# A change to a kernel

A Trainium2 kernel in raw Bass for eight cores. Each change is traced through the code before it is run; then its result is given, and at the end why.

## The reference

~~~python
import numpy as np
import jax
import jax.numpy as jnp
def _softmax(x, axis=-1):
    return jax.nn.softmax(x, axis=axis)
def _gelu(x):
    return jax.nn.gelu(x, approximate=True)
def _silu(x):
    return jax.nn.silu(x)
def _sigmoid(x):
    return jax.nn.sigmoid(x)
def _layernorm(x, axis=-1, eps=1e-5):
    m = jnp.mean(x, axis=axis, keepdims=True)
    v = jnp.var(x, axis=axis, keepdims=True)
    return (x - m) / jnp.sqrt(v + eps)
def _scatter_add(tgt, idx, src, axis=0):
    return tgt.at[idx].add(src)
def _segment_sum(src, seg, n):
    return jax.ops.segment_sum(src, seg, n)
kernel_name = 'mk_rec_standalone_d1_rec_55a00e'
def setup_inputs(seed: int = 0):
    np.random.seed(seed)
    _w = jnp.asarray
    def _rec_inputs():
        import jax
        import jax.numpy as jnp
        _rk = jax.random.key(seed)
        r_emb_inputs = 7.22013e-05 + 1.00017 * jax.random.normal(jax.random.fold_in(_rk, 1), (4096, 16, 256), jnp.float32)
        return r_emb_inputs
    r_emb_inputs = _rec_inputs()
    def _L0_rec_setup():
        import jax, jax.numpy as jnp
        import numpy as np
        NUM_FIELDS = 16
        EMBED = 256
        BATCH = 2048
        NUM_PAIRS = NUM_FIELDS * (NUM_FIELDS - 1) // 2
        key = jax.random.key(seed)
        k1, k2, k3 = jax.random.split(key, 3)
        emb_inputs = jax.random.normal(k1, (BATCH, NUM_FIELDS, EMBED), dtype=jnp.float32)
        bound = 1.0 / np.sqrt(NUM_PAIRS)
        weight = jax.random.uniform(k2, (NUM_PAIRS, EMBED, EMBED), dtype=jnp.float32, minval=-bound, maxval=bound)
        bias = jax.random.uniform(k3, (NUM_PAIRS, EMBED), dtype=jnp.float32, minval=-bound, maxval=bound)
        return {'emb_inputs': emb_inputs, 'weight': weight, 'bias': bias}
    _L0_rec_all = _L0_rec_setup()
    _L0_rec_in = {k: v for k, v in _L0_rec_all.items() if k in ('weight', 'bias', )}
    del _L0_rec_all
    return {
        "r_emb_inputs": r_emb_inputs,
        "L0_rec_weight": _L0_rec_in["weight"],
        "L0_rec_bias": _L0_rec_in["bias"],
    }
def reference(r_emb_inputs, L0_rec_weight, L0_rec_bias):
    import jax
    import jax.numpy as jnp
    def _L0_rec_ref(emb_inputs, weight, bias):
        import jax, jax.numpy as jnp
        import numpy as np
        NUM_FIELDS = 16
        EMBED = 256
        BATCH = 2048
        NUM_PAIRS = NUM_FIELDS * (NUM_FIELDS - 1) // 2
        row_idx, col_idx = np.triu_indices(NUM_FIELDS, k=1)
        p = emb_inputs[:, row_idx]
        q = emb_inputs[:, col_idx]
        out = jnp.einsum('bpe,pef->bpf', p, weight) * q + bias
        return out
    y = _L0_rec_ref(r_emb_inputs, L0_rec_weight, L0_rec_bias)
    return y
_drawn_inputs = setup_inputs
def setup_inputs(seed=0):
    import zlib
    import numpy as np
    out = dict(_drawn_inputs(seed))
    spreads = {}
    factors = {}
    for name, (base, spread) in spreads.items():
        noise = np.random.default_rng([zlib.crc32(name.encode()), seed]).standard_normal(out[name].shape)
        drawn = base * np.exp(spread * noise) if base else spread * noise
        out[name] = jnp.asarray(drawn.astype(out[name].dtype))
    for name, factor in factors.items():
        out[name] = (out[name] * factor).astype(out[name].dtype)
    return out
~~~

## The kernel

This version passes the check below.

~~~python
from contextlib import ExitStack
import concourse.bass as bass
from concourse import mybir
from concourse.alu_op_type import AluOpType as ALU
F32 = mybir.dt.float32
F32R = mybir.dt.float32r
BF16 = mybir.dt.bfloat16
ACT_IDENTITY = mybir.ActivationFunctionType.Identity
CORES = 8
P = 128
BATCH, FIELDS, EMBED = 4096, 16, 256
ROWS = BATCH // CORES
HALVES = EMBED // P
ALL = slice(0, HALVES)
ALL_ROWS = slice(0, ROWS)
PAIRS = [(i, j) for i in range(FIELDS) for j in range(i + 1, FIELDS)]
HEAD_ROWS = 4
BLOCK_ROWS = 7
WALK = [(i, j) for i in range(HEAD_ROWS) for j in range(i + 1, HEAD_ROWS)]
WALK += [(i, j) for j in range(HEAD_ROWS, FIELDS) for i in range(min(j, BLOCK_ROWS))]
WALK += [(i, j) for i in range(BLOCK_ROWS, FIELDS) for j in range(i + 1, FIELDS)]
N = len(WALK)
OUT_INDEX = [PAIRS.index(pair) for pair in WALK]
FIRST_AS_ROW = [min(n for n, (i, _) in enumerate(WALK) if i == row) for row in range(FIELDS - 1)]
FIRST_USE = [min(n for n, pair in enumerate(WALK) if field in pair) for field in range(FIELDS)]
DUO = 2
RAW_SLOTS = 8
WEIGHT_SLOTS = 6
SPLIT_SLOTS = 8
PSUM_SLOTS = 4
PRODUCT_SLOTS = 3
RESULT_SLOTS = 6
assert N % DUO == RAW_SLOTS % DUO == WEIGHT_SLOTS % DUO == 0
HEAD = RAW_SLOTS
W_PIECES = [(0, 1, slice(k, k + 1)) for k in range(HALVES)] + [(n, n + 1, ALL) for n in range(1, HEAD)]
HEAD_PIECES = len(W_PIECES)
W_PIECES += [(n, n + DUO, ALL) for n in range(HEAD, N, DUO)]
W_PIECES_DONE = [max(m for m, (a, b, _) in enumerate(W_PIECES) if a <= n < b) + 1 for n in range(N)]
DUO_SEMS = RAW_SLOTS // DUO
SPLIT_LEAD = 4
VECTOR_PIECES = sum(first < SPLIT_LEAD for first, _, _ in W_PIECES)
FIRST_LOADS = [(False, 1), (False, 2), (True, 1), (False, 3), (False, 4), (True, 2), (False, 5)]
SECOND_LOADS = [(True, 3), (False, 6), (False, 7)]
W_LOADS = [(first - 1, False, m) for m, (first, _, _) in enumerate(W_PIECES) if first >= HEAD]
X_LOADS = [(min(FIRST_USE[j] + 1, FIRST_AS_ROW[j] - 1 if j < FIELDS - 1 else N), True, j)
           for j in range(HEAD_ROWS, FIELDS)]
LOADS = sorted(W_LOADS + X_LOADS)
LOAD_LEAD = 9
LAST = N - 1
UNITS = [(n, ALL, ALL_ROWS) for n in range(LAST - 1)]
UNITS += [(LAST - 1, slice(h, h + 1), ALL_ROWS) for h in range(HALVES)] + [(LAST, slice(0, 1), ALL_ROWS)]
CHUNKS = [(LAST, slice(1, 2), slice(r, r + ROWS // 2)) for r in range(0, ROWS, ROWS // 2)]
ALL_UNITS = UNITS + CHUNKS
CHUNK_SLOTS = [u % RESULT_SLOTS for u in range(len(UNITS), len(ALL_UNITS))]
WARM_UP = 19
WARM_COLUMNS = 256
def w_splits(n):
    return [m for m, (first, _, _) in enumerate(W_PIECES)
            if (0 < first < SPLIT_LEAD if n is None else first - SPLIT_LEAD == n)]
def x_splits(n):
    return [row for row in range(1, FIELDS - 1)
            if (FIRST_AS_ROW[row] < SPLIT_LEAD if n is None else FIRST_AS_ROW[row] - SPLIT_LEAD == n)]
def w_at(piece, slots):
    first, end, k = piece
    return slice(first % slots, first % slots + end - first), k
def stores_into(slot, units):
    return sum(u % RESULT_SLOTS == slot for u in range(units))
def bilinear_interactions(nc, x_first, x, w_first, w_head, weight, bias, out):
    with ExitStack() as ctx:
        def sb(name, shape, dt):
            return ctx.enter_context(nc.sbuf_tensor(name, shape, dt))
        def sem(name):
            return ctx.enter_context(nc.semaphore(name))
        w_raw = sb("w_raw", [P, RAW_SLOTS, HALVES, EMBED], F32)
        w_hi = sb("w_hi", [P, WEIGHT_SLOTS, HALVES, EMBED], F32R)
        w_lo = sb("w_lo", [P, WEIGHT_SLOTS, HALVES, EMBED], F32R)
        x_raw = sb("x_raw", [P, FIELDS, HALVES, ROWS], F32)
        x_hi = sb("x_hi", [P, SPLIT_SLOTS, HALVES, ROWS], F32R)
        x_lo = sb("x_lo", [P, SPLIT_SLOTS, HALVES, ROWS], F32R)
        product = sb("product", [P, PRODUCT_SLOTS, HALVES, ROWS], F32)
        result = sb("result", [P, RESULT_SLOTS, HALVES, ROWS], F32)
        chunk_product = sb("chunk_product", [P, len(CHUNKS), ROWS // 2], F32)
        bias_sb = sb("bias_sb", [P, N, HALVES], F32)
        table = sb("table", [P, 1], F32)
        xw = ctx.enter_context(nc.psum_tensor("xw", [P, PSUM_SLOTS, HALVES, ROWS], F32))
        head_w_loaded = [sem(f"head_w_loaded{m}") for m in range(HEAD_PIECES)]
        duo_loaded = [sem(f"duo_loaded{s}") for s in range(DUO_SEMS)]
        first_field_loaded = [sem(f"first_field_loaded{k}") for k in range(HALVES)]
        x_loaded = [sem(f"x_loaded{field}") for field in range(1, FIELDS)]
        bias_loaded = sem("bias_loaded")
        w_hi_made = sem("w_hi_made")
        vector_w_split = sem("vector_w_split")
        w_split = sem("w_split")
        first_x_hi_made = sem("first_x_hi_made")
        first_x_split = sem("first_x_split")
        head_x_hi_made = sem("head_x_hi_made")
        x_hi_made = sem("x_hi_made")
        x_split = sem("x_split")
        summed = sem("summed")
        multiplied = sem("multiplied")
        biased = sem("biased")
        chunk_multiplied = sem("chunk_multiplied")
        chunk_biased = sem("chunk_biased")
        stored = [sem(f"stored{s}") for s in range(RESULT_SLOTS)]
        ones = nc.const_aps.tensor(1.0, [P, WARM_COLUMNS], BF16)
        block = ctx.enter_context(nc.Block())
        def wait_w_split(engine, n):
            if W_PIECES_DONE[n] <= VECTOR_PIECES:
                engine.wait_ge(vector_w_split, W_PIECES_DONE[n])
            else:
                engine.wait_ge(w_split, W_PIECES_DONE[n] - VECTOR_PIECES)
        @block.sync
        def _(sp):
            def load_pair(n):
                sp.dma_start(w_raw[:, n], w_head[n - 1]).then_inc(head_w_loaded[n + HALVES - 1], 16)
            def load_duo(m):
                first, end, k = W_PIECES[m]
                duo = m - HEAD_PIECES
                wait_w_split(sp, end - 1 - RAW_SLOTS)
                slots, _ = w_at(W_PIECES[m], RAW_SLOTS)
                sp.dma_start(w_raw[:, slots], weight[duo]).then_inc(duo_loaded[duo % DUO_SEMS], 16)
            def load_field(field):
                sp.dma_start(x_raw[:, field], x[field - 1]).then_inc(x_loaded[field - 1], 16)
            def load(loads):
                for _, is_field, index in loads:
                    if is_field:
                        load_field(index)
                    else:
                        load_duo(index)
            def store(u):
                n, halves, rows = ALL_UNITS[u]
                slot = u % RESULT_SLOTS
                sp.dma_start(out[OUT_INDEX[n], :, halves, rows], result[:, slot, halves, rows]
                             ).then_inc(stored[slot], 16)
            for k in range(HALVES):
                sp.dma_start(x_raw[:, 0, k], x_first[k]).then_inc(first_field_loaded[k], 16)
            for is_field, index in FIRST_LOADS:
                load_field(index) if is_field else load_pair(index)
            sp.dma_start(bias_sb[:], bias).then_inc(bias_loaded, 16)
            for is_field, index in SECOND_LOADS:
                load_field(index) if is_field else load_pair(index)
            load(due for due in LOADS if due[0] < LOAD_LEAD)
            for u, (n, halves, _) in enumerate(UNITS):
                if halves.start == 0:
                    load(due for due in LOADS if due[0] == n + LOAD_LEAD)
                sp.wait_ge(biased, u + 1)
                store(u)
            sp.wait_ge(chunk_biased, 1)
            store(len(UNITS))
            late = [slot for slot in range(RESULT_SLOTS) if slot not in CHUNK_SLOTS] + CHUNK_SLOTS
            for slot in late:
                sp.wait_ge(stored[slot], 16 * stores_into(slot, len(ALL_UNITS)))
        @block.vector
        def _(dve):
            def make_w_hi(m):
                if m < HEAD_PIECES:
                    dve.wait_ge(head_w_loaded[m], 16)
                else:
                    duo = m - HEAD_PIECES
                    dve.wait_ge(duo_loaded[duo % DUO_SEMS], 16 * (duo // DUO_SEMS + 1))
                raw, k = w_at(W_PIECES[m], RAW_SLOTS)
                split, _ = w_at(W_PIECES[m], WEIGHT_SLOTS)
                nc.vector.tensor_copy(w_hi[:, split, k], w_raw[:, raw, k]).then_inc(w_hi_made, 1)
            def make_w_lo(m):
                dve.wait_ge(w_hi_made, m + 1)
                raw, k = w_at(W_PIECES[m], RAW_SLOTS)
                split, _ = w_at(W_PIECES[m], WEIGHT_SLOTS)
                nc.vector.tensor_tensor(w_lo[:, split, k], w_raw[:, raw, k], w_hi[:, split, k].bitcast(F32),
                                        ALU.subtract).then_inc(vector_w_split, 1)
            def make_first_x_lo(k):
                dve.wait_ge(first_x_hi_made, k + 1)
                nc.vector.tensor_tensor(x_lo[:, 0, k], x_raw[:, 0, k], x_hi[:, 0, k].bitcast(F32),
                                        ALU.subtract).then_inc(first_x_split, 1)
            def make_x_hi(row):
                dve.wait_ge(x_loaded[row - 1], 16)
                nc.vector.tensor_copy(x_hi[:, row % SPLIT_SLOTS], x_raw[:, row]).then_inc(x_hi_made, 1)
            def make_x_lo(row):
                slot = row % SPLIT_SLOTS
                if row < HEAD_ROWS:
                    dve.wait_ge(head_x_hi_made, row)
                else:
                    dve.wait_ge(x_hi_made, row - HEAD_ROWS + 1)
                nc.vector.tensor_tensor(x_lo[:, slot], x_raw[:, row], x_hi[:, slot].bitcast(F32),
                                        ALU.subtract).then_inc(x_split, 1)
            for k in range(HALVES):
                make_w_hi(k)
                make_w_lo(k)
                make_first_x_lo(k)
            for m in w_splits(None):
                make_w_hi(m)
                make_w_lo(m)
                if m == VECTOR_PIECES - 2:
                    for row in x_splits(None):
                        make_x_lo(row)
            for u, (n, halves, rows) in enumerate(UNITS):
                _, j = WALK[n]
                dve.wait_ge(summed, u + 1)
                if n == FIRST_USE[j]:
                    dve.wait_ge(x_loaded[j - 1], 16)
                if u >= PRODUCT_SLOTS:
                    dve.wait_ge(biased, u - PRODUCT_SLOTS + 1)
                nc.vector.tensor_tensor(product[:, u % PRODUCT_SLOTS, halves, rows],
                                        xw[:, u % PSUM_SLOTS, halves, rows],
                                        x_raw[:, j, halves, rows], ALU.mult).then_inc(multiplied, 1)
                if halves.start > 0:
                    continue
                for row in x_splits(n):
                    if row >= HEAD_ROWS:
                        make_x_hi(row)
                for m in w_splits(n):
                    make_w_hi(m)
                for row in x_splits(n):
                    make_x_lo(row)
            for c, (n, halves, rows) in enumerate(CHUNKS):
                u = len(UNITS) + c
                _, j = WALK[n]
                half = halves.start
                dve.wait_ge(summed, u + 1)
                nc.vector.tensor_tensor(chunk_product[:, c], xw[:, u % PSUM_SLOTS, half, rows],
                                        x_raw[:, j, half, rows], ALU.mult).then_inc(chunk_multiplied, 1)
                dve.wait_ge(chunk_multiplied, c + 1)
                if c == 0:
                    dve.wait_ge(bias_loaded, 16)
                dve.wait_ge(stored[CHUNK_SLOTS[c]], 16 * stores_into(CHUNK_SLOTS[c], u))
                nc.vector.tensor_scalar(result[:, CHUNK_SLOTS[c], half, rows], chunk_product[:, c],
                                        bias_sb[:, n, half:half + 1], None, ALU.add).then_inc(chunk_biased, 1)
        @block.gpsimd
        def _(pool):
            def make_w_lo(m):
                pool.wait_ge(w_hi_made, m + 1)
                raw, k = w_at(W_PIECES[m], RAW_SLOTS)
                split, _ = w_at(W_PIECES[m], WEIGHT_SLOTS)
                nc.gpsimd.tensor_tensor(w_lo[:, split, k], w_raw[:, raw, k], w_hi[:, split, k].bitcast(F32),
                                        ALU.subtract).then_inc(w_split, 1)
            for n in range(N):
                for m in w_splits(n):
                    make_w_lo(m)
        @block.tensor
        def _(pe):
            def products(u, half, k, terms, start, stop):
                n, _, rows = ALL_UNITS[u]
                f = slice(half * P, (half + 1) * P)
                row = WALK[n][0] % SPLIT_SLOTS
                for t, (w, xs) in enumerate(terms):
                    done = nc.tensor.matmul(xw[:, u % PSUM_SLOTS, half, rows],
                                            w[:, n % WEIGHT_SLOTS, k, f], xs[:, row, k, rows],
                                            start=start and t == 0, stop=stop and t == len(terms) - 1)
                return done
            for _ in range(WARM_UP):
                nc.tensor.matmul(xw[:, PSUM_SLOTS - 1, 0, 0:WARM_COLUMNS], ones[:, 0:P], ones,
                                 start=True, stop=True)
            for k in range(HALVES):
                first, last = k == 0, k == HALVES - 1
                pe.wait_ge(first_x_hi_made, k + 1)
                pe.wait_ge(w_hi_made, k + 1)
                for half in range(HALVES):
                    products(0, half, k, [(w_hi, x_hi)], first, False)
                pe.wait_ge(vector_w_split, k + 1)
                for half in range(HALVES):
                    products(0, half, k, [(w_lo, x_hi)], False, False)
                pe.wait_ge(first_x_split, k + 1)
                for half in range(HALVES):
                    done = products(0, half, k, [(w_hi, x_lo)], False, last)
            done.then_inc(summed, 1)
            for u, (n, halves, rows) in enumerate(ALL_UNITS[1:], 1):
                row = WALK[n][0]
                if row > 0 and n == FIRST_AS_ROW[row] and halves.start == 0:
                    pe.wait_ge(x_split, row)
                if halves.start == 0 and W_PIECES_DONE[n] != W_PIECES_DONE[n - 1]:
                    wait_w_split(pe, n)
                if u >= PSUM_SLOTS:
                    pe.wait_ge(multiplied, u - PSUM_SLOTS + 1)
                for half in range(halves.start, halves.stop):
                    for k in range(HALVES):
                        done = products(u, half, k, [(w_lo, x_hi), (w_hi, x_lo), (w_hi, x_hi)],
                                        k == 0, k == HALVES - 1)
                done.then_inc(summed, 1)
        @block.scalar
        def _(act):
            def make_x_hi(row):
                act.wait_ge(x_loaded[row - 1], 16)
                for k in range(HALVES):
                    made = nc.scalar.activation(x_hi[:, row % SPLIT_SLOTS, k], x_raw[:, row, k], ACT_IDENTITY)
                made.then_inc(head_x_hi_made, 1)
            for k in range(HALVES):
                act.dma_start(w_raw[:, 0, k], w_first[k]).then_inc(head_w_loaded[k], 16)
            nc.scalar.activation(table[:], nc.const_aps.tensor(0.0, [P, 1], F32), ACT_IDENTITY)
            for k in range(HALVES):
                act.wait_ge(first_field_loaded[k], 16)
                nc.scalar.activation(x_hi[:, 0, k], x_raw[:, 0, k], ACT_IDENTITY).then_inc(first_x_hi_made, 1)
            for row in x_splits(None):
                make_x_hi(row)
            act.wait_ge(bias_loaded, 16)
            for u, (n, halves, rows) in enumerate(UNITS):
                for row in x_splits(n):
                    if row < HEAD_ROWS:
                        make_x_hi(row)
                act.wait_ge(multiplied, u + 1)
                if u >= RESULT_SLOTS:
                    act.wait_ge(stored[u % RESULT_SLOTS], 16 * (u // RESULT_SLOTS))
                for half in range(halves.start, halves.stop):
                    added = nc.scalar.activation(result[:, u % RESULT_SLOTS, half, rows],
                                                 product[:, u % PRODUCT_SLOTS, half, rows], ACT_IDENTITY,
                                                 bias=bias_sb[:, n, half:half + 1])
                added.then_inc(biased, 1)
            n, halves, rows = CHUNKS[-1]
            act.wait_ge(chunk_biased, len(CHUNKS))
            act.dma_start(out[OUT_INDEX[n], :, halves, rows], result[:, CHUNK_SLOTS[-1], halves, rows]
                          ).then_inc(stored[CHUNK_SLOTS[-1]], 16)
def build_program():
    nc = bass.Bass("TRN2", target_bir_lowering=False)
    x_first = nc.dram_tensor("x_first", (HALVES, P, ROWS), F32, kind="ExternalInput").ap()
    x = nc.dram_tensor("x", (FIELDS - 1, P, HALVES, ROWS), F32, kind="ExternalInput").ap()
    w_first = nc.dram_tensor("w_first", (HALVES, P, EMBED), F32, kind="ExternalInput").ap()
    w_head = nc.dram_tensor("w_head", (HEAD - 1, P, HALVES, EMBED), F32, kind="ExternalInput").ap()
    weight = nc.dram_tensor("weight", ((N - HEAD) // DUO, P, DUO, HALVES, EMBED), F32, kind="ExternalInput").ap()
    bias = nc.dram_tensor("bias", (P, N, HALVES), F32, kind="ExternalInput").ap()
    out = nc.dram_tensor("out", (N, P, HALVES, ROWS), F32, kind="ExternalOutput").ap()
    bilinear_interactions(nc, x_first, x, w_first, w_head, weight, bias, out)
    return nc
def kernel(r_emb_inputs, L0_rec_weight, L0_rec_bias):
    import numpy as np
    from concourse.bass_utils import run_bass_kernel_spmd
    x = np.asarray(r_emb_inputs).reshape(CORES, ROWS, FIELDS, HALVES, P).transpose(0, 2, 4, 3, 1)
    x_first = np.ascontiguousarray(x[:, 0].transpose(0, 2, 1, 3))
    x_rest = np.ascontiguousarray(x[:, 1:])
    w = np.asarray(L0_rec_weight)[OUT_INDEX].reshape(N, HALVES, P, EMBED)
    w_rest = w[HEAD:].reshape((N - HEAD) // DUO, DUO, HALVES, P, EMBED).transpose(0, 3, 1, 2, 4)
    b = np.asarray(L0_rec_bias)[OUT_INDEX].reshape(N, HALVES, P).transpose(2, 0, 1)
    shared = {"w_first": np.ascontiguousarray(w[0]), "w_head": np.ascontiguousarray(w[1:HEAD].transpose(0, 2, 1, 3)),
              "weight": np.ascontiguousarray(w_rest), "bias": np.ascontiguousarray(b)}
    nc = build_program()
    ran = run_bass_kernel_spmd(nc, [{"x_first": x_first[core], "x": x_rest[core], **shared} for core in range(CORES)],
                               core_ids=list(range(CORES)))
    result = np.empty((BATCH, N, EMBED), np.float32)
    for core in range(CORES):
        got = ran.results[core]["out"]
        result[core * ROWS:(core + 1) * ROWS].reshape(ROWS, N, HALVES, P)[:] = got.transpose(3, 0, 2, 1)
    return result
~~~

## The check

Each version is built for the chip and then run in the instruction-level simulator with its race detector on. The run must end, and the outputs must be finite and agree with the reference within bounds. A version can fail by a data race, a semaphore race, a deadlock, NaN or inf, wrong values, a read of memory that it has not written, or a refusal by the build. The simulator fills memory that was never written with NaN and refuses most reads of bytes that still belong to an earlier tile. The race detector takes semaphore waits and drains, with what follows from them, as order. Queue order serves between TensorE's matmuls and transposes, except in the row-tile case below; on another engine it does not order a compute instruction's write after an earlier compute instruction's read, whatever the distance. It also counts as data races, when nothing orders them, two engines on one PSUM bank and 32-partition quadrant, reads included; two matmuls from different row tiles of one tiling mode into one bank and quadrant; and two Pool instructions in which different Q7 cores both read or both write the same 16 partitions, the cores being counted from each operand's start partition. A wait on an engine's compute instruction covers its earlier compute instructions. Most reads of SBUF or PSUM bytes last written under another tensor's name are refused, padding included.

## Change 1, to the kernel above

~~~diff
--- before.py
+++ after.py
@@ -32,15 +32,18 @@
 RESULT_SLOTS = 6
 assert N % DUO == RAW_SLOTS % DUO == WEIGHT_SLOTS % DUO == 0
 HEAD = RAW_SLOTS
-W_PIECES = [(0, 1, slice(k, k + 1)) for k in range(HALVES)] + [(n, n + 1, ALL) for n in range(1, HEAD)]
+K_PAIRS = 3
+W_PIECES = [(n, n + 1, slice(k, k + 1)) for k in range(HALVES) for n in range(K_PAIRS)]
+K_PIECES = len(W_PIECES)
+W_PIECES += [(n, n + 1, ALL) for n in range(K_PAIRS, HEAD)]
 HEAD_PIECES = len(W_PIECES)
 W_PIECES += [(n, n + DUO, ALL) for n in range(HEAD, N, DUO)]
 W_PIECES_DONE = [max(m for m, (a, b, _) in enumerate(W_PIECES) if a <= n < b) + 1 for n in range(N)]
 DUO_SEMS = RAW_SLOTS // DUO
 SPLIT_LEAD = 4
 VECTOR_PIECES = sum(first < SPLIT_LEAD for first, _, _ in W_PIECES)
-FIRST_LOADS = [(False, 1), (False, 2), (True, 1), (False, 3), (False, 4), (True, 2), (False, 5)]
-SECOND_LOADS = [(True, 3), (False, 6), (False, 7)]
+FIRST_LOADS = [(True, 1), (False, 3), (False, 4), (True, 2)]
+SECOND_LOADS = [(False, 5), (True, 3), (False, 6), (False, 7)]
 W_LOADS = [(first - 1, False, m) for m, (first, _, _) in enumerate(W_PIECES) if first >= HEAD]
 X_LOADS = [(min(FIRST_USE[j] + 1, FIRST_AS_ROW[j] - 1 if j < FIELDS - 1 else N), True, j)
            for j in range(HEAD_ROWS, FIELDS)]
@@ -56,7 +59,7 @@
 WARM_COLUMNS = 256
 def w_splits(n):
     return [m for m, (first, _, _) in enumerate(W_PIECES)
-            if (0 < first < SPLIT_LEAD if n is None else first - SPLIT_LEAD == n)]
+            if (K_PAIRS <= first < SPLIT_LEAD if n is None else first - SPLIT_LEAD == n)]
 def x_splits(n):
     return [row for row in range(1, FIELDS - 1)
             if (FIRST_AS_ROW[row] < SPLIT_LEAD if n is None else FIRST_AS_ROW[row] - SPLIT_LEAD == n)]
@@ -112,7 +115,7 @@
         @block.sync
         def _(sp):
             def load_pair(n):
-                sp.dma_start(w_raw[:, n], w_head[n - 1]).then_inc(head_w_loaded[n + HALVES - 1], 16)
+                sp.dma_start(w_raw[:, n], w_head[n - K_PAIRS]).then_inc(head_w_loaded[K_PIECES + n - K_PAIRS], 16)
             def load_duo(m):
                 first, end, k = W_PIECES[m]
                 duo = m - HEAD_PIECES
@@ -134,6 +137,8 @@
                              ).then_inc(stored[slot], 16)
             for k in range(HALVES):
                 sp.dma_start(x_raw[:, 0, k], x_first[k]).then_inc(first_field_loaded[k], 16)
+                for n in range(1 - k, K_PAIRS):
+                    sp.dma_start(w_raw[:, n, k], w_first[k, n]).then_inc(head_w_loaded[k * K_PAIRS + n], 16)
             for is_field, index in FIRST_LOADS:
                 load_field(index) if is_field else load_pair(index)
             sp.dma_start(bias_sb[:], bias).then_inc(bias_loaded, 16)
@@ -182,16 +187,14 @@
                     dve.wait_ge(x_hi_made, row - HEAD_ROWS + 1)
                 nc.vector.tensor_tensor(x_lo[:, slot], x_raw[:, row], x_hi[:, slot].bitcast(F32),
                                         ALU.subtract).then_inc(x_split, 1)
-            for k in range(HALVES):
-                make_w_hi(k)
-                make_w_lo(k)
-                make_first_x_lo(k)
+            for m in range(K_PIECES):
+                make_w_hi(m)
+                make_w_lo(m)
+                if m % K_PAIRS == 0:
+                    make_first_x_lo(m // K_PAIRS)
             for m in w_splits(None):
                 make_w_hi(m)
                 make_w_lo(m)
-                if m == VECTOR_PIECES - 2:
-                    for row in x_splits(None):
-                        make_x_lo(row)
             for u, (n, halves, rows) in enumerate(UNITS):
                 _, j = WALK[n]
                 dve.wait_ge(summed, u + 1)
@@ -204,6 +207,9 @@
                                         x_raw[:, j, halves, rows], ALU.mult).then_inc(multiplied, 1)
                 if halves.start > 0:
                     continue
+                if n == 0:
+                    for row in x_splits(None):
+                        make_x_lo(row)
                 for row in x_splits(n):
                     if row >= HEAD_ROWS:
                         make_x_hi(row)
@@ -251,29 +257,50 @@
                                  start=True, stop=True)
             for k in range(HALVES):
                 first, last = k == 0, k == HALVES - 1
-                pe.wait_ge(first_x_hi_made, k + 1)
-                pe.wait_ge(w_hi_made, k + 1)
-                for half in range(HALVES):
-                    products(0, half, k, [(w_hi, x_hi)], first, False)
-                pe.wait_ge(vector_w_split, k + 1)
-                for half in range(HALVES):
-                    products(0, half, k, [(w_lo, x_hi)], False, False)
-                pe.wait_ge(first_x_split, k + 1)
-                for half in range(HALVES):
-                    done = products(0, half, k, [(w_hi, x_lo)], False, last)
-            done.then_inc(summed, 1)
-            for u, (n, halves, rows) in enumerate(ALL_UNITS[1:], 1):
+                for n in range(K_PAIRS):
+                    m = k * K_PAIRS + n
+                    pe.wait_ge(first_x_hi_made, k + 1)
+                    pe.wait_ge(w_hi_made, m + 1)
+                    for half in range(HALVES):
+                        products(n, half, k, [(w_hi, x_hi)], first, False)
+                    pe.wait_ge(vector_w_split, m + 1)
+                    for half in range(HALVES):
+                        products(n, half, k, [(w_lo, x_hi)], False, False)
+                    pe.wait_ge(first_x_split, k + 1)
+                    for half in range(HALVES):
+                        done = products(n, half, k, [(w_hi, x_lo)], False, last)
+                    if last:
+                        done.then_inc(summed, 1)
+            for u, (n, halves, rows) in enumerate(ALL_UNITS[K_PAIRS:], K_PAIRS):
                 row = WALK[n][0]
-                if row > 0 and n == FIRST_AS_ROW[row] and halves.start == 0:
-                    pe.wait_ge(x_split, row)
-                if halves.start == 0 and W_PIECES_DONE[n] != W_PIECES_DONE[n - 1]:
-                    wait_w_split(pe, n)
                 if u >= PSUM_SLOTS:
                     pe.wait_ge(multiplied, u - PSUM_SLOTS + 1)
-                for half in range(halves.start, halves.stop):
-                    for k in range(HALVES):
-                        done = products(u, half, k, [(w_lo, x_hi), (w_hi, x_lo), (w_hi, x_hi)],
-                                        k == 0, k == HALVES - 1)
+                new_row = row > 0 and n == FIRST_AS_ROW[row] and halves.start == 0
+                if n < HEAD:
+                    pe.wait_ge(w_hi_made, W_PIECES_DONE[n])
+                    if new_row and row < HEAD_ROWS:
+                        pe.wait_ge(head_x_hi_made, row)
+                    for half in range(HALVES):
+                        for k in range(HALVES):
+                            products(u, half, k, [(w_hi, x_hi)], k == 0, False)
+                    wait_w_split(pe, n)
+                    for half in range(HALVES):
+                        for k in range(HALVES):
+                            products(u, half, k, [(w_lo, x_hi)], False, False)
+                    if new_row:
+                        pe.wait_ge(x_split, row)
+                    for half in range(HALVES):
+                        for k in range(HALVES):
+                            done = products(u, half, k, [(w_hi, x_lo)], False, k == HALVES - 1)
+                else:
+                    if new_row:
+                        pe.wait_ge(x_split, row)
+                    if halves.start == 0 and W_PIECES_DONE[n] != W_PIECES_DONE[n - 1]:
+                        wait_w_split(pe, n)
+                    for half in range(halves.start, halves.stop):
+                        for k in range(HALVES):
+                            done = products(u, half, k, [(w_lo, x_hi), (w_hi, x_lo), (w_hi, x_hi)],
+                                            k == 0, k == HALVES - 1)
                 done.then_inc(summed, 1)
         @block.scalar
         def _(act):
@@ -282,8 +309,7 @@
                 for k in range(HALVES):
                     made = nc.scalar.activation(x_hi[:, row % SPLIT_SLOTS, k], x_raw[:, row, k], ACT_IDENTITY)
                 made.then_inc(head_x_hi_made, 1)
-            for k in range(HALVES):
-                act.dma_start(w_raw[:, 0, k], w_first[k]).then_inc(head_w_loaded[k], 16)
+            act.dma_start(w_raw[:, 0, 0], w_first[0, 0]).then_inc(head_w_loaded[0], 16)
             nc.scalar.activation(table[:], nc.const_aps.tensor(0.0, [P, 1], F32), ACT_IDENTITY)
             for k in range(HALVES):
                 act.wait_ge(first_field_loaded[k], 16)
@@ -311,8 +337,8 @@
     nc = bass.Bass("TRN2", target_bir_lowering=False)
     x_first = nc.dram_tensor("x_first", (HALVES, P, ROWS), F32, kind="ExternalInput").ap()
     x = nc.dram_tensor("x", (FIELDS - 1, P, HALVES, ROWS), F32, kind="ExternalInput").ap()
-    w_first = nc.dram_tensor("w_first", (HALVES, P, EMBED), F32, kind="ExternalInput").ap()
-    w_head = nc.dram_tensor("w_head", (HEAD - 1, P, HALVES, EMBED), F32, kind="ExternalInput").ap()
+    w_first = nc.dram_tensor("w_first", (HALVES, K_PAIRS, P, EMBED), F32, kind="ExternalInput").ap()
+    w_head = nc.dram_tensor("w_head", (HEAD - K_PAIRS, P, HALVES, EMBED), F32, kind="ExternalInput").ap()
     weight = nc.dram_tensor("weight", ((N - HEAD) // DUO, P, DUO, HALVES, EMBED), F32, kind="ExternalInput").ap()
     bias = nc.dram_tensor("bias", (P, N, HALVES), F32, kind="ExternalInput").ap()
     out = nc.dram_tensor("out", (N, P, HALVES, ROWS), F32, kind="ExternalOutput").ap()
@@ -327,7 +353,8 @@
     w = np.asarray(L0_rec_weight)[OUT_INDEX].reshape(N, HALVES, P, EMBED)
     w_rest = w[HEAD:].reshape((N - HEAD) // DUO, DUO, HALVES, P, EMBED).transpose(0, 3, 1, 2, 4)
     b = np.asarray(L0_rec_bias)[OUT_INDEX].reshape(N, HALVES, P).transpose(2, 0, 1)
-    shared = {"w_first": np.ascontiguousarray(w[0]), "w_head": np.ascontiguousarray(w[1:HEAD].transpose(0, 2, 1, 3)),
+    shared = {"w_first": np.ascontiguousarray(w[:K_PAIRS].transpose(1, 0, 2, 3)),
+              "w_head": np.ascontiguousarray(w[K_PAIRS:HEAD].transpose(0, 2, 1, 3)),
               "weight": np.ascontiguousarray(w_rest), "bias": np.ascontiguousarray(b)}
     nc = build_program()
     ran = run_bass_kernel_spmd(nc, [{"x_first": x_first[core], "x": x_rest[core], **shared} for core in range(CORES)],
~~~

### Trace

1. The diff, in order.
   - Constants: `K_PAIRS = 3`. Pieces 0–5 are pairs 0–2 split by contraction half, then whole pairs 3–7, then duos. `HEAD_PIECES`, `W_PIECES_DONE`, `VECTOR_PIECES` and the length of `head_w_loaded` follow. `FIRST_LOADS`/`SECOND_LOADS` lose pairs 1 and 2, and pair 5 moves to the second list.
   - `w_splits(None)`: lower bound becomes `K_PAIRS`.
   - Sync: `load_pair` is re-indexed; five DMAs from `w_first[k, n]` are added.
   - Vector: prologue over six pieces; `make_x_lo` for row 1 moves behind unit 0's multiply.
   - Tensor: prologue covers units 0–2 (PSUM slots 0–2); units 3–7 get term-by-term waits; later units keep the old form.
   - Scalar: one weight DMA instead of two.
   - Shapes and host arrays of `w_first` and `w_head`.

2. Tables. `WALK` begins (0,1),(0,2),(0,3),(1,2),(1,3),(2,3),(0,4),(1,4),(2,4),(3,4), so `FIRST_AS_ROW` is 0, 3, 5, 9, 14 for rows 0–4. Pieces: 0,1,2 are k=0 of pairs 0–2; 3,4,5 are k=1; 6–10 are pairs 3–7; 11 is the duo (8,9). `HEAD_PIECES` = 11. `W_PIECES_DONE` is 4,5,6,7,8,9,10,11 for n=0–7 and 12 for 8 and 9. `VECTOR_PIECES` = 6+1 = 7. `w_splits(None)` = [6]; `w_splits(0..3)` = [7],[8],[9],[10]; `w_splits(4)` = [11]. Each piece is named once in order, so `w_hi_made` counts pieces exactly.

3. Are all head pieces loaded on the semaphore that is waited on? Scalar raises index 0. Sync raises `k * K_PAIRS + n`: 1, 2 for k=0 (`range(1, 3)`) and 3, 4, 5 for k=1. `load_pair(n)` raises 6+n-3: pairs 3–7 give 6–10, and the two lists hold 3, 4, 5, 6, 7. Each of the eleven gets one DMA of 16. `w_head[n - K_PAIRS]` runs over 0–4 of 5. Fields 1, 2, 3 remain in the lists. Every index is in range and unique.

4. Host layout. `w[:K_PAIRS].transpose(1, 0, 2, 3)` is (HALVES, 3, P, EMBED), as declared, and `w_first[k, n]` is [128, 256], matching `w_raw[:, n, k]`. `w[3:8].transpose(0, 2, 1, 3)` is (5, P, HALVES, EMBED). Contents agree with the slots.

5. Raw weight reuse. Duo 11 writes raw slots 0 and 1. `wait_w_split(sp, 1)` becomes `vector_w_split` ≥ 5, covering pieces 0–4, thus both halves of pairs 0 and 1; each low split itself waits on its high split. Duo 12 (slots 2, 3) waits for 7, covering 5 and 6. Duo 13 waits with n=5: DONE 9, so `w_split` ≥ 2, the Pool pieces 7 and 8. Does interleaving by k let a max leave out an earlier piece? No: the counts are cumulative in piece order.
   `duo_loaded` remains in step with `duo = m - HEAD_PIECES`: duo d+4 is issued only after duo d's wait and split.

6. Split weight slots (six). Pieces 0–8 fill slots 0–5 for the first time. Piece 9 (pair 6, slot 0) is made after unit 2's multiply, behind `summed` ≥ 3, so unit 0's matmuls have finished. Piece 10 (slot 1) comes after `summed` ≥ 4. Duo 11 (slots 2, 3) comes behind `summed` ≥ 5, with units 2 and 3 done. Pool's low write waits on `w_hi_made`, inheriting that order.

7. Tensor prologue. For k=0, n=0,1,2, m=0,1,2; for k=1, m=3,4,5. Each trip waits `first_x_hi_made` k+1, `w_hi_made` m+1, `vector_w_split` m+1, `first_x_split` k+1. Vector makes the first-field low part after m=0 and m=3, before later pieces, and Scalar supplies its high part. No wait depends on a multiply, so no cycle appears.
   Accumulation: six groups are open together. `xw` has 512 fp32 per slot and half, one 2 KiB bank each, so slots 0–2 take six distinct banks. The Trainium skill's PSUM page limits a `first_mm` clear to its own bank and quadrants, so no group clears another. `start` is set only on k=0's first high×high term; `stop` only on k=1's last. The warm-up's bank is slot 3, restarted by unit 3.
   `summed` rises for n=0, 1, 2 in order at k=1. When Vector reads unit 0, Tensor writes slots 1–3: other banks.

8. Unit 3, pair (1,2), row 1. Waits: `w_hi_made` ≥ 7 (piece 6), `head_x_hi_made` ≥ 1, `vector_w_split` ≥ 7, then `x_split` ≥ 1 before `(w_hi, x_lo)`. Is reading `x_hi` before `x_split` uncovered? The new `head_x_hi_made` wait closes it: the increment sits on Scalar's second activation, and a wait covers that engine's earlier compute instructions.
   Row 1's low part is now made after unit 0's multiply, needing `summed` ≥ 1, which the prologue gives without unit 3. No deadlock there.

9. Units 4–7. Unit 4 waits `multiplied` ≥ 1, `w_hi_made` ≥ 8 (made in Vector's trip 0), `w_split` ≥ 1. Unit 5 is row 2: `multiplied` ≥ 2, `w_hi_made` ≥ 9, `head_x_hi_made` ≥ 2, `w_split` ≥ 2, `x_split` ≥ 2. Scalar makes row 2 in its trip u=1, before waiting for `multiplied` 2; its trip 0 needs only `multiplied` 1 and the bias, already issued. Vector's trip 1 then makes row 2's low part, the second `x_split` increment.
   Units 6 and 7 need `w_hi_made` 10 and 11 from trips 2 and 3 and `w_split` 3 and 4; `multiplied` 3 and 4 come from those same trips. Rows 0 and 1 were waited for earlier on Tensor. Half 0 and half 1 again have separate banks, with one start each at k=0.

10. Old branch. Unit 8: DONE 12 against 11, so `w_split` ≥ 5, which is piece 11; Pool's wait carries the high part. Unit 9 waits `x_split` ≥ 3; row 3 is split in trip 5. A middle row, 4 at n=14, waits for 4. The tail: unit (118, half 0) waits for the last duo (118,119); half 1, unit 119 and the chunks have the same DONE or a start above 0 and add no weight wait. PSUM reuse keeps `multiplied` ≥ u-3 for all u ≥ 4. These agree with the producers.

11. Removed waits. Units 1 and 2 lost the loop's `wait_w_split`; the prologue's `vector_w_split` replaces it. `x_split` stays for every new row. Two more semaphores make about 52. The three-term arithmetic covers both k for each unit, only reordered in the fp32 sum.

12. Weighing. No gap was found in loads, slots, banks, counts or values. The riskiest new access is Tensor's early read of row 1 and row 2 `x_hi`, closed by `pe.wait_ge(head_x_hi_made, row)`; the six open groups are closed by their separate banks. The forecast is a pass.

Verdict before the run: it passes the check (chance of passing: 96 in 100).

### Result

The version passed the check. It also gave the right result on a Trainium2 chip.

## Why change 1 passed

A near version read memory that it had not written, or went out of bounds:

~~~text
RuntimeError: Attempt to read data for sbuf tensor x_lo (id: 11) accessed memory that's uninitialized
~~~

From that version to this one:

~~~diff
--- before.py
+++ after.py
@@ -196,7 +196,4 @@
                 make_w_hi(m)
                 make_w_lo(m)
-                if m == VECTOR_PIECES - 2:
-                    for row in x_splits(None):
-                        make_x_lo(row)
             for u, (n, halves, rows) in enumerate(UNITS):
                 _, j = WALK[n]
@@ -211,4 +208,7 @@
                 if halves.start > 0:
                     continue
+                if n == 0:
+                    for row in x_splits(None):
+                        make_x_lo(row)
                 for row in x_splits(n):
                     if row >= HEAD_ROWS:
~~~

The easiest place to break was the low part of row 1. The new pieces make `VECTOR_PIECES` 7, and the new bound `K_PAIRS <= first < SPLIT_LEAD` leaves `w_splits(None)` as [6]. The old guard `m == VECTOR_PIECES - 2` asks for 5, which that loop no longer visits; before the change it asked for 3, in [2, 3, 4]. Left in place, the guard never fires and `make_x_lo(1)` never runs.

The near version is exactly that. Its Vector trip for n = 1 still makes row 2's low part, because `summed` reaches 2 in the prologue. That raises `x_split` to 1, which meets unit 3's `pe.wait_ge(x_split, row)` for row 1. The `(w_hi, x_lo)` matmuls then read slot 1 unwritten. The message names `x_lo` and prints no slot; by the code, slot 1 is the only slot of `x_lo` that Tensor reaches unwritten there. The rule, from the code, is that `x_split` counts rows and does not identify them.

In this version `if n == 0:` issues `make_x_lo(1)` after unit 0's multiply. That trip's wait, `summed` ≥ 1, is met by the prologue, and the wait inside `make_x_lo`, `head_x_hi_made` ≥ 1, by Scalar before its unit loop, so neither waits on unit 3. Row 2's low part follows in the next trip, so count 1 means row 1 and count 2 means row 2. The early `x_hi` read is covered by `pe.wait_ge(head_x_hi_made, row)`.

The trace in hindsight. The forecast was right. Step 8 decided it: row 1's low part is made after unit 0's multiply, on a `summed` that needs no unit 3. Step 9 adds that row 2's is "the second `x_split` increment", which ties each count to its row. Step 2 gave `w_splits(None)` = [6] and `VECTOR_PIECES` = 7, from which the old guard's failure follows, though the trace did not draw that out. The final weighing put the early `x_hi` read first, while the near version's run shows `x_lo` as the place that broke. The pass settles the load indices, slot reuse and the six open groups for the check; the chip run separately gave the right result.

To carry over. When a change regroups the pieces behind a list, re-evaluate every guard that picks one index from that list, and check that it is still visited. Where the skipped work raises a counting semaphore, see whether a later item's increment can meet its wait, giving an unwritten read instead of a hang.
